# A change to a kernel

A Trainium2 kernel in raw Bass. Each change is traced through the code before it is run; then its result is given, and at the end why.

## The inputs

The reference program's inputs, by name, type and shape:

~~~text
x: float32 [8, 256, 128]
ctx_768: float32 [8, 256, 96]
L0_xattn_W_Q: float32 [128, 128]
L0_xattn_W_K: float32 [96, 128]
L0_xattn_W_V: float32 [96, 128]
L0_xattn_W_O: float32 [128, 128]
L0_xattn_ln_lat_g: float32 [128]
L0_xattn_ln_lat_b: float32 [128]
L0_xattn_ln_in_g: float32 [96]
L0_xattn_ln_in_b: float32 [96]
L0_ffn_W_r: float32 [128, 128]
L0_ffn_W_k: float32 [128, 128]
L0_ffn_W_v: float32 [128, 128]
L0_ffn_mu_r: float32 [128]
L0_ffn_mu_k: float32 [128]
L1_xattn_Wq: float32 [128, 128]
L1_xattn_bq: float32 [128]
L1_xattn_Wk: float32 [96, 128]
L1_xattn_bk: float32 [128]
L1_xattn_Wv: float32 [96, 128]
L1_xattn_bv: float32 [128]
L1_xattn_W1: float32 [128, 256]
L1_xattn_b1: float32 [256]
L1_xattn_W2: float32 [256, 128]
L1_xattn_b2: float32 [128]
L1_ffn_router_w: float32 [8, 128]
L1_ffn_w_gate: float32 [8, 256, 128]
L1_ffn_w_up: float32 [8, 256, 128]
L1_ffn_w_down: float32 [8, 128, 256]
L2_xattn_Wq: float32 [128, 128]
L2_xattn_bq: float32 [128]
L2_xattn_Wk: float32 [96, 128]
L2_xattn_bk: float32 [128]
L2_xattn_Wv: float32 [96, 128]
L2_xattn_bv: float32 [128]
L2_xattn_Wo: float32 [128, 128]
L2_xattn_bo: float32 [128]
L2_ffn_ln_g: float32 [128]
L2_ffn_ln_b: float32 [128]
L2_ffn_rW: float32 [128, 8]
L2_ffn_rb: float32 [8]
L2_ffn_W1: float32 [8, 128, 256]
L2_ffn_b1: float32 [8, 256]
L2_ffn_W2: float32 [8, 256, 128]
L2_ffn_b2: float32 [8, 128]
L3_xattn_ln1_g: float32 [128]
L3_xattn_ln1_b: float32 [128]
L3_xattn_ln2_g: float32 [96]
L3_xattn_ln2_b: float32 [96]
L3_xattn_Wq: float32 [128, 128]
L3_xattn_bq: float32 [128]
L3_xattn_Wk: float32 [96, 128]
L3_xattn_bk: float32 [128]
L3_xattn_Wv: float32 [96, 128]
L3_xattn_bv: float32 [128]
L3_xattn_Wo: float32 [128, 128]
L3_xattn_bo: float32 [128]
L3_ffn_gate_w: float32 [8, 128]
L3_ffn_w1: float32 [8, 128, 128]
L3_ffn_w2: float32 [8, 128, 128]
L3_ffn_w3: float32 [8, 128, 128]
L3_ffn_w1s: float32 [1, 128, 128]
L3_ffn_w2s: float32 [1, 128, 128]
L3_ffn_w3s: float32 [1, 128, 128]
~~~

## The kernel

This version passes the check below. Parts that the changes do not touch are left out, as marked.

~~~python
from contextlib import ExitStack
import math
import concourse.bass as bass
from concourse import mybir
import numpy as np
F32 = mybir.dt.float32
BF16 = mybir.dt.bfloat16
I32 = mybir.dt.int32
ALU = mybir.AluOpType
ACT = mybir.ActivationFunctionType
AX = mybir.AxisListType.X
P = 128
B = 8
T = 256
D = 128
C = 96
NT = B * T // P
EPS = 1e-5
NBLK = 4
BLK = B * T // NBLK
BT = BLK // P
# ... lines 22 to 30 left out
PACKS = {
    "consts": [("ident", 128), ("index", 8), ("upper", 128), ("iota", 128), ("earlier", 64), ("fulls", 8)],
# ... lines 33 to 39 left out
    "att3": [("wq", 128), ("wk", 128), ("wv", 128), ("bq", 1), ("bk", 1), ("bv", 128), ("wo", 128), ("bo", 128),
# ... lines 41 to 49 left out
SORTED = ("moe1", "moe3")
EXPERT = {"moe1": 768, "moe3": 384}
PART = {"moe1": (range(0, 8), range(8, NT)), "moe3": (range(0, 6), range(6, 12), range(12, NT))}
NORMED = {"moe1": (range(0, 8), range(8, 14), range(14, NT)), "moe3": PART["moe3"]}
# ... lines 54 to 57 left out
TILES = {s: tuple(part_tiles(tiles) for tiles in PART[s]) for s in SORTED}
PART_AT = {s: tuple(sum(TILES[s][:g]) for g in range(len(PART[s]))) for s in SORTED}
ALL_TILES = {s: sum(TILES[s]) for s in SORTED}
MOST_TILES = max(ALL_TILES.values())
MOST_TOKENS = max(len(tiles) for s in SORTED for tiles in PART[s])
# ... lines 63 to 65 left out
SORT_STEPS = {"stats": ((-1, 3), (2, 3)), "rstd": ((-1, 4), (2, 4)), "norm": ((-1, 8), (2, 6)), "logits": (-1, 15),
              "top": (0, 1), "exp": (0, 2), "first": (0, 4), "second": (0, 6), "mark": (0, 8), "rank": (0, 9),
              "place": (0, 11), "weigh": (1, 12), "load": (2, 6)}
TURN_STEPS = ((-1, 10), (-1, 12), (2, 13), (2, 15))
TURNED_STEPS = ((-1, 11), (-1, 13), (3, 0), (3, 1))
SEND_FROM = 14
ZERO_STEPS = range(-14, -2)
# ... lines 73 to 84 stand in the diff
IN_FLIGHT = 3
REGISTERS = 3
SEND_TILE = 5
FETCH_TILE = 25
ROW_BEATS = {8: [1, 2, 3, 4, 4, 5, 5, 6], 16: [1 + u for u in range(16)]}
# ... lines 90 to 99 left out
MIX_BEATS = {"stats": (5, 5), "rstd": (6, 6), "norm": (7, 10), "turn": (3, 5), "turned": (4, 6), "rk": (6, 10), "gate": (7, 11),
             "gated": (5, 6), "mixed": (6, 7)}
CHAIN = ("turn", "finish", "turn_o", "ot", "proj", "hid", "proj2", "residual")
CHAIN_BEATS = {8: (1, 2, 4, 5, 6, None, None, 7), 16: (1, 2, 4, 5, 6, 7, 9, 10)}
H = HEADS
PER_BATCH = {s: (1, 8) for s in ATT}
PER_MIX = {"ffn0": (1, 8)}
ALL_ATT = {s: (1, 8) for s in (*ATT, "att3")}
AT_ONCE = ("moe1", "moe2", "att3", "moe3")
GROUPS = {s: PART[s] if s in SORTED else (range(0, NT - BT), range(NT - BT, NT)) for s in ("moe1", "moe2", "att3", "moe3")}
# ... lines 110 to 112 left out
PER_PART = {s: (len(PART[s]), 1) for s in SORTED}
CHUNKED = {s: (len(CHUNKS[s]), 1) for s in SORTED}
EVENTS = {
# ... lines 116 to 120 left out
    "zt_psum": {**PER_BATCH, **{s: (4, 1) for s in AT_ONCE}, **CHUNKED, "att3": (8, 1)},
    "zt_ready": {**PER_BATCH, **{s: (4, 1) for s in AT_ONCE}, **CHUNKED, "att3": (8, 1)},
    "x_plus": {"moe2": (2, 1)},
    "x_updated": {**ALL_ATT, "moe2": (8, 4), "moe3": (1, 4)},
    "joined": {s: (NT, 1) for s in SORTED},
# ... lines 126 to 133 left out
    "xb_ready": {s: (1, 8) for s in ("att1", "att2", "att3")},
# ... lines 135 to 164 left out
    "s_psum": {"att3": (1, 8)},
    "smax_ready": {"att3": (1, 8)},
    "nbias_ready": {"att3": (1, 8)},
    "p_ready": {"att3": (1, 8)},
    "rden_ready": {"att3": (1, 8)},
    "pt_psum": {"att3": (1, 8)},
    "pt_ready": {"att3": (1, 8)},
    "pv_psum": {"att3": (1, 8)},
    "logits_psum": {s: (len(GROUPS[s]), 1) for s in MOE},
    "route_steps": {s: (n, 1) for s, n in ROUTE_STEPS.items()},
    "route_exp_in": {s: (len(GROUPS[s]), 1) for s in MOE},
    "route_exp": {s: (len(GROUPS[s]), 1) for s in MOE},
# ... lines 177 to 221 left out
def build(nc, args, out):
    counts = Counts()
    done = counts.done
    with ExitStack() as ctx:
# ... lines 226 to 299 left out
        shared_gate, shared_h = (stack[2][:, :, :, :].rearrange("p h a t -> p (h a t)").bitcast(F32)
# ... lines 301 to 312 left out
        place = sb("place", [P, 2, MOST_TOKENS])
# ... lines 314 to 336 left out
        gathered = [nc.dram_tensor(f"gathered_{g}", (TILES["moe1"][g] * P, D), F32, kind="Internal").ap() for g in range(2)]
        averaged = {(s, g): nc.dram_tensor(f"outputs_{s}_{g}", (TILES[s][g] * P, D), F32, kind="Internal").ap()
                    for s in SORTED for g in range(len(PART[s]))}
# ... lines 340 to 348 left out
        def max_chain(link):
            return lambda s: [row_beats(s)[-1] + MAX_CHAIN[H[s]]["split turn copy".split().index(link)]]
        def head_number(s, a, u):
            return B * sum(H[t] for t in ATT[:ATT.index(s)]) + a * H[s] + u
# ... lines 353 to 358 left out
        def buf(s, b):
            return (B * ATT.index(s) + b) % 3
# ... lines 361 to 375 left out
        def due(flow, step, u, role, beats):
            tail, total = step[0], B * len(FLOWS[flow])
            lag, at = "pmad".index(role), 0
# ... lines 379 to 391 left out
        def chain(link):
            def beats(s):
                k = CHAIN_BEATS[H[s]][CHAIN.index(link)]
# ... lines 395 to 421 left out
        def turn_event(s, i):
            return 4 if s == "att3" and i == 3 else i
        def context_event(i):
            return 4 + i if i else 3
# ... lines 426 to 432 stand in the diff
            n = B * ATT.index(s) + b - back
            return (ATT[n // B], n % B) if n >= 0 else None
        def valid(b):
            return 0 <= b < B
        def wait(eng, name, stage, b, k=None):
            value = done(name, stage, b, k)
            if isinstance(value, int) and value <= 0:
                return
            eng.wait_ge(sem[name], value)
        def before(stage):
            names = [s for s in STAGES if s != "ffn0"]
            return names[names.index(stage) - 1] if names.index(stage) else None
        def after(stage):
            return STAGES[STAGES.index(stage) + 1]
        def wait_x(eng, stage):
            prev = before(stage)
            if prev:
                eng.wait_ge(sem["x_updated"], done("x_updated", prev, 99))
        def uses(s, b):
            return [st for st in ATT for i in range(B)
                    if buf(st, i) == buf(s, b) and (ATT.index(st), i) <= (ATT.index(s), b)]
# ... lines 454 to 459 left out
        def part_of(s, j):
            return [g for g in range(len(PART[s])) if j >= PART_AT[s][g]][-1]
        def table_of(s, g):
            return gathered[g % 2]
        def serial(s, j):
            return sum(ALL_TILES[t] for t in SORTED[:SORTED.index(s)]) + j
        def ring(s, j, n):
            return serial(s, j) % n, 16 * (serial(s, j) // n + 1)
        def loads_of(s):
            heads, j = [], 0
            while j < ALL_TILES[s]:
                alone = j + 1 in (*PART_AT[s], ALL_TILES[s]) or serial(s, j) % AHEAD == AHEAD - 1
# ... lines 472 to 474 left out
        def arrival(s, j):
            head = [h for h, _ in loads_of(s) if h <= j][-1]
            i = serial(s, head) % AHEAD
            same = [h for t in SORTED[:SORTED.index(s) + 1] for h, _ in loads_of(t)
                    if serial(t, h) % AHEAD == i and serial(t, h) <= serial(s, head)]
            return i, 16 * len(same)
        def sending(s, t, k):
            n = (SORTED.index(s) * NT + t) * 2 + k
            return n % IN_FLIGHT, 16 * (n // IN_FLIGHT + 1)
        def sends_of(s, t, i):
            return 16 * len(range(i, (SORTED.index(s) * NT + t) * 2, IN_FLIGHT))
        def fetched(s, t, k):
            n = (SORTED.index(s) * NT + t) * 2 + k
            return n % BACK, 16 * (n // BACK + 1)
        def wait_outputs(eng, s, g):
            for j in range(PART_AT[s][g] + TILES[s][g] - KEPT, PART_AT[s][g] + TILES[s][g]):
# ... lines 491 to 498 left out
        def _(sp):
# ... lines 500 to 510 left out
            for s in ("moe1", "att2", "att3"):
                sp.dma_start(pack[s][:, 0:cols[s]], args[s]).then_inc(loaded[s], 16)
            def load_tile(s, j):
                g, (i, landed) = part_of(s, j), ring(s, j, AHEAD)
                if j == PART_AT[s][g]:
# ... lines 516 to 520 left out
                if j + n > AHEAD:
                    wait(sp, "taken_psum", s, 0, j + n - 1 - AHEAD)
                at = (j - PART_AT[s][g]) * P
                sp.dma_start(taken[:, i:i + n, :], table_of(s, g)[at:at + n * P, :].rearrange("(n p) d -> p n d", p=P))\
                    .then_inc(taken_in[i], 16)
            def clear_rows(n):
                s = "moe1"
                count = ALL_TILES[s] // len(ZERO_STEPS) + 1
                for g in range(len(PART[s])):
# ... lines 530 to 580 left out
            sp.wait_ge(sem["x_updated"], done("x_updated", "moe2", 99))
            sp.dma_start(pack["moe3"][:, 0:cols["moe3"]], args["moe3"]).then_inc(loaded["moe3"], 16)
            pass_tiles("moe3")
            for blk in range(NBLK):
                wait(sp, "x_updated", "moe3", blk)
                wait(sp, "joined", "moe3", 0, (blk + 1) * BT - 1)
                sp.dma_start(out.rearrange("(n p) d -> p n d", p=P)[:, blk * BT:(blk + 1) * BT, :],
                             x_sb[:, blk * BT:(blk + 1) * BT, :]).then_inc(stored, 16)
            sp.wait_ge(stored, 16 * NBLK)
        @block.vector
        def _(dve):
# ... lines 592 to 599 left out
            def take_stats(s, n, context):
# ... lines 601 to 603 left out
                if s == "att2":
                    wait(dve, "joined", before(s), 0, 2 * n + 1)
# ... lines 606 to 631 left out
            def stats_all(s, g, tiles):
                if tiles[-1] == NT - 1:
                    wait_x(dve, s)
                elif before(s) in MOE:
                    wait(dve, "x_updated", before(s), tiles[-1] // BT, E - 1)
                else:
                    wait(dve, "x_updated", before(s), tiles[-1] // 2)
# ... lines 639 to 648 left out
            def apply_all(s, g, tiles):
                wait(dve, "moments_ready", s, 0, g)
                wait(dve, "rstd_ready", s, 0, g)
                wait(dve, "zt_psum", before(s), 99)
                for t in tiles:
                    last = dve.tensor_scalar(z[:, t, :], x_sb[:, t, :], moments[:, t, 0:1], rstd[:, 0, t:t + 1],
                                             ALU.subtract, ALU.mult)
                    if t in [chunk[-1] for chunk in chunks_of(s)]:
                        last.then_inc(sem["z_ready"], 1)
            def plus_norm(s, g):
                tiles = GROUPS[s][g]
                wait(dve, "zt_psum", s, 0, tiles[-1] // BT)
# ... lines 661 to 676 left out
            def residual(s, d):
# ... lines 678 to 682 left out
                dve.tensor_tensor(x_sb[:, 2 * d:2 * d + 2, :],
                                  ps[:, ND, 2 * D:4 * D].rearrange("p (t c) -> p t c", t=2), base, ALU.add)\
                    .then_inc(sem["x_updated"], 1)
# ... lines 686 to 788 left out
            def mix_take_stats(f):
                s = "ffn0"
                wait(dve, "x_updated", "att0", f)
# ... lines 792 to 817 left out
            def batch_stats(b, last_of=None):
                wait(dve, "x_updated", "att3", b)
# ... lines 820 to 824 left out
            def single_head():
# ... lines 826 to 829 left out
                for step in range(B + 2):
# ... lines 831 to 865 left out
                    if valid(d):
                        wait(dve, "proj_psum", s, d)
                        wait(dve, "xb_ready", s, d)
                        dve.tensor_tensor(x_sb[:, 2 * d:2 * d + 2, :], ps[:, 6, 0:2 * D].rearrange("p (t c) -> p t c", t=2),
                                          xb[:, :, :], ALU.add).then_inc(sem["x_updated"], 1)
# ... lines 871 to 895 left out
            def route_logits(s, g):
                chain, over, idx, lgg, rtg, rsg, wg = router_of(s, g)
                lp = logits_at(s, GROUPS[s][g]).rearrange("p (n e) -> p n e", e=E)
                wait(dve, "logits_psum", s, 0, g)
                if s == "moe2":
                    rb = par(s, "rb").unsqueeze(1).to_broadcast([P, len(GROUPS[s][g]), E])
                    chain(dve.tensor_tensor(lgg, lp, rb, ALU.add))
                else:
                    chain(dve.tensor_copy(lgg, lp))
                chain(dve.tensor_reduce(rsg[0], lgg, AX, ALU.max))
                dve.tensor_tensor(rtg[0], lgg, over(rsg[0]), ALU.subtract).then_inc(sem["route_exp_in"], 1)
            def route_pick(s, g, rounds=(0, 1), piece=None):
                chain, over, idx, e_all, rtg, rsg, wg = router_of(s, g)
                for r in rounds:
                    src = e_all if r == 0 else rtg[0]
                    if piece != 1:
                        if r == 0:
                            wait(dve, "route_exp", s, 0, g)
                            chain(dve.tensor_reduce(rsg[0], e_all, AX, ALU.add))
                            chain(dve.reciprocal(rsg[3], rsg[0]))
                        chain(dve.tensor_reduce(rsg[1], src, AX, ALU.max))
                        chain(dve.tensor_tensor(rtg[1], src, over(rsg[1]), ALU.is_equal))
                    if piece != 0:
                        chain(dve.tensor_tensor(rtg[1], rtg[1], idx, ALU.mult))
                        chain(dve.tensor_reduce(rsg[2], rtg[1], AX, ALU.min))
                        chain(dve.tensor_tensor(rtg[2 - r], over(rsg[2]), idx, ALU.is_equal))
                        if r == 0:
                            chain(dve.scalar_tensor_tensor(out=rtg[0], in0=rtg[2], scalar=-2.0, in1=e_all,
                                                           op0=ALU.mult, op1=ALU.add))
            def route_weights(s, g):
                chain, over, idx, e_all, rtg, rsg, wg = router_of(s, g)
                chain(dve.tensor_tensor(rtg[2], rtg[2], rtg[1], ALU.add))
                chain(dve.tensor_tensor(rtg[2], rtg[2], e_all, ALU.mult))
                if s == "moe3":
                    dve.tensor_tensor(wg, rtg[2], over(rsg[3]), ALU.mult).then_inc(sem["weights_ready"], 1)
                else:
                    chain(dve.tensor_tensor(rtg[2], rtg[2], over(rsg[3]), ALU.mult))
                    chain(dve.tensor_reduce(rsg[0], rtg[2], AX, ALU.add))
                    if s == "moe2":
                        chain(dve.tensor_scalar(rsg[0], rsg[0], 1e-8, None, ALU.max))
                    chain(dve.reciprocal(rsg[1], rsg[0]))
                    dve.tensor_tensor(wg, rtg[2], over(rsg[1]), ALU.mult).then_inc(sem["weights_ready"], 1)
                assert s in SORTED or steps_taken[s] == (g + 1) * ROUTE_STEPS[s] // 2
                assert s in SORTED or steps_taken["moe1"] == ROUTE_STEPS["moe1"], steps_taken
                wait(dve, "weights_ready", s, 0, g)
            def mark_picks(s, g):
                chain, over, idx, e_all, rtg, rsg, wg = router_of(s, g)
                if g:
                    wait(dve, "ranks_psum", s, 0, g - 1)
                n = len(GROUPS[s][g])
                dve.tensor_copy(picks[:, 0, 0:n, :], rtg[2])
                dve.tensor_tensor(picks16[:, 0:n, :], rtg[2], rtg[1], ALU.add).then_inc(sem["picked"], 1)
                chain(dve.tensor_copy(picks[:, 1, 0:n, :], rtg[1]))
            def place_tokens(s, g, part):
                chain, over, idx, e_all, rtg, rsg, wg = router_of(s, g)
                tiles, at = GROUPS[s][g], lists_of(s)
                n, ts = len(tiles), slice(tiles[0], tiles[-1] + 1)
# ... lines 953 to 956 left out
                ends = flat(at, 2048 + 320, TILES[s][g], E)
                ended = flat(at, 2048 + 560, TILES[s][g])
                if part == 0:
# ... lines 960 to 968 left out
                if part == 1:
# ... lines 970 to 972 left out
                    chain(dve.tensor_reduce(place[:, :, 0:n], each, AX, ALU.add))
                    dve.tensor_copy(placed[:, :, ts], place[:, :, 0:n]).then_inc(sem["placed_ready"], 1)
                if part == 2:
                    chain(dve.tensor_tensor(each, picked, wg.unsqueeze(1).to_broadcast([P, 2, n, E]), ALU.mult))
                    chain(dve.tensor_reduce(share[:, :, ts], each, AX, ALU.add))
                if part == 3:
                    chain(dve.tensor_tensor(full[:, 2, :], full[:, 0, :], full[:, 1, :], ALU.add))
                    chain(dve.tensor_tensor(ends, full[:, 2, :].unsqueeze(1).to_broadcast([P, TILES[s][g], E]),
                                            par("consts", "iota")[:, 0:TILES[s][g]].unsqueeze(2).to_broadcast([P, TILES[s][g], E]),
                                            ALU.is_le))
                    chain(dve.tensor_reduce(ended, ends, AX, ALU.add))
                    dve.tensor_scalar(expert_at[:, PART_AT[s][g]:PART_AT[s][g] + TILES[s][g]], ended, float(E - 1), float(EXPERT[s]),
                                      ALU.min, ALU.mult).then_inc(sem["experts_ready"], 1)
            def scale_rows(s, g):
                tiles = GROUPS[s][g]
                ts = slice(tiles[0], tiles[-1] + 1)
                for k in range(2):
                    last = dve.tensor_tensor(rows_of[:, k, ts, :], z[:, ts, :],
                                             share[:, k, ts].unsqueeze(2).to_broadcast([P, len(tiles), D]), ALU.mult)
                last.then_inc(sem["rows_scaled"], 1)
            def join_outputs(s, t):
                for k in range(2):
# ... lines 995 to 1001 stand in the diff
                        last = dve.scalar_tensor_tensor(out=x_sb[:, t, :], in0=back[:, n, :], scalar=share[:, k, t:t + 1],
                                                        in1=x_sb[:, t, :], op0=ALU.mult, op1=ALU.add)
                    if k == 0:
                        router_of(s, 0)[0](last)
                last.then_inc(sem["joined"], 1)
            def beside_tile(s, j):
                at = SORT_BEATS
                if j == at["top"]:
                    route_logits(s, 1)
                if j in at["first"]:
                    route_pick(s, 1, (0,), at["first"].index(j))
                if j == at["second"][0]:
                    route_pick(s, 1, (1,))
                if j == at["mark"]:
                    mark_picks(s, 1)
                if j == at["weigh"]:
                    route_weights(s, 1)
                if j in at["place"]:
                    place_tokens(s, 1, at["place"].index(j))
                if j == at["place"][2]:
                    place_tokens(s, 1, 3)
                if j in JOIN_TILES:
                    join_outputs(s, JOIN_TILES.index(j))
# ... lines 1025 to 1069 stand in the diff
                assert steps_taken[s] == ROUTE_STEPS[s], steps_taken
            def multiply_shared(s, blk):
                wait(dve, "shared_gate", s, blk)
                dve.tensor_tensor(shared_h[:, blk, :], ps[:, shared_banks(blk)[1], :], shared_gate[:, blk, :], ALU.mult)\
# ... lines 1074 to 1079 stand in the diff
            def beside_last_tiles(e):
                first = EARLY[0]
                if e == 0:
                    dve.wait_ge(loaded[first], 16)
                    take_stats(first, 0, False)
# ... lines 1085 to 1088 left out
            def sorted_tiles(s):
                tiles, w = ALL_TILES[s], EXPERT[s] // 3
                for j in range(-2, tiles + 1):
                    if 0 <= j + 1 < tiles:
                        i = (j + 1) % 2
                        dve.wait_ge(sem["gate_done"], done("gate_done", s, 0, j + 1))
                        dve.wait_ge(sem["ht_psum"], done("ht_psum", s, 0, j - 1)) if j >= 1 else None
                        dve.tensor_tensor(hidden[:, i, 0:w], ps[:, i, w:2 * w], gate_of[:, i, 0:w], ALU.mult)\
                            .then_inc(sem["h_ready"], 1)
                    if 0 <= j - 1:
                        i, landed = ring(s, j - 1, KEPT)
                        dve.wait_ge(sem["y_psum"], done("y_psum", s, 0, j - 1))
                        if landed > 16:
                            dve.wait_ge(y_out[i], landed - 16)
                        dve.tensor_copy(y_kept[:, i, :], ps[:, 4, 0:D]).then_inc(sem["y_ready"], 1)
                    beside_tile(s, j) if s == "moe1" else beside_late_tile(s, j)
            def add_bias_of_block(i):
                s = "moe2"
                wait(dve, "bias_psum", s, 0, i)
                wait(dve, "x_updated", s, 0, i + 2)
                xs = x_sb[:, i * BT:(i + 1) * BT, :]
                dve.tensor_tensor(xs, xs, ps[:, 6, :].rearrange("p (t c) -> p t c", t=BT), ALU.add)\
                    .then_inc(sem["bias_added"], 1)
                wait(dve, "bias_added", s, 0, i)
            def beside_first_block(s, e):
                if e == 1:
                    plus_norm(s, 1)
                    route_logits(s, 1)
                if e == 3:
                    route_pick(s, 1)
                if e == 4:
                    route_weights(s, 1)
                if s == "moe2" and e >= 4:
                    add_bias_of_block(e - 4)
            def add_y(s, blk, e):
                wait(dve, "y_psum", s, blk, e)
                wait(dve, "x_updated", s, blk, e - 1)
                for t in range(BT):
                    xt = x_sb[:, bass.ds(blk * BT + t, 1), :].rearrange("p a d -> p (a d)")
                    w = weights[:, bass.ds(blk * BT + t, 1), e:e + 1].rearrange("p a d -> p (a d)")
                    last = dve.scalar_tensor_tensor(out=xt, in0=ps[:, 4 + e % 2, t * D:(t + 1) * D],
                                                    scalar=w, in1=xt, op0=ALU.mult, op1=ALU.add)
                last.then_inc(sem["x_updated"], 1)
            def block_of(s, blk, first=False, final=False):
                for e in range(E):
                    if first and e == 0:
                        route_logits(s, 0)
                        route_pick(s, 0)
                        route_weights(s, 0)
# ... lines 1138 to 1143 left out
                    if final and s == "moe2" and e == 1:
                        stats_all("att3", 0, GROUPS["att3"][0])
                    if final and s == "moe2" and e == 3:
                        apply_all("att3", 0, GROUPS["att3"][0])
            def experts(s):
                dve.wait_ge(loaded[s], 16)
                if s == "moe1":
                    stats_all(s, len(NORMED[s]) - 1, NORMED[s][-1])
                    apply_all(s, len(NORMED[s]) - 1, NORMED[s][-1])
                    sorted_tiles(s)
# ... lines 1154 to 1158 left out
                apply_all(s, 1, GROUPS[s][1])
                plus_norm(s, 0)
                block_of(s, 0, True)
                with dve.Fori(1, NBLK - 1) as blk:
                    block_of(s, blk)
                block_of(s, NBLK - 1, final=True)
                add_y(s, NBLK - 1, E - 1)
            for s in STAGES:
# ... lines 1167 to 1170 left out
                elif s == "att3":
# ... lines 1172 to 1175 left out
        def _(pool):
            pool.wait_ge(const_ready, 1)
            def make_rstd_all(s, g, tiles):
                wait(pool, "moments_ready", s, 0, g)
                wait(pool, "z_ready", before(s), 99)
                wait(pool, "x_plus", "moe2", 99) if s == "att3" else None
# ... lines 1182 to 1205 left out
            def add_bias(s, d):
                wait(pool, "mixed", "ffn0", 99) if s == "att1" and d == B - 1 else None
                wait(pool, "x_updated", s, d - 1)
                wait(pool, "joined", "moe1", 0, 2 * d + 1) if s == "att2" else None
# ... lines 1210 to 1296 left out
            def send_row(s, g, t, k):
# ... lines 1298 to 1301 left out
                    wait(pool, "placed_ready", s, 0, g)
                if landed > 16:
                    pool.wait_ge(sent[i], landed - 16)
                if s == "moe3":
# ... lines 1306 to 1312 stand in the diff
                    done_heads = SEND_FROM + 2 * n - COL_BEAT[16]
                    wait(pool, "cols_psum", "att" + s[3:], B - 2 + done_heads // 16, done_heads % 16)
                at = bass.IndirectOffsetOnAxis(ap=placed[:, k, t:t + 1], axis=0)
                row = rows_of[:, k, t, :] if s == "moe3" else z[:, t, :]
                pool.indirect_dma_start(table_of(s, g), at, row, None).then_inc(sent[i], 16)
            def fetch_output(s, t, k):
                g = [t in tiles for tiles in GROUPS[s]].index(True)
# ... lines 1320 to 1322 left out
                if landed > 16:
                    at = 2 * (t - BACK // 2) + k
                    wait(pool, "joined", s, 0, at // 2)
# ... lines 1326 to 1329 left out
                if s == "moe3" and LATE_FETCHES[g] is not None:
                    at = LATE_FETCHES[g] + 2 * (t - GROUPS[s][g][0]) + k
                    wait(pool, "taken_psum", s, 0, min(at, ALL_TILES[s] - 1))
                if s == "moe1" and t < 2 * FETCHED_EARLY:
                    wait(pool, "taken_psum", s, 0, min(FETCH_TILE + 2 * t + k, ALL_TILES[s] - 1))
                at = bass.IndirectOffsetOnAxis(ap=placed[:, k, t:t + 1], axis=0)
                pool.indirect_dma_start(back[:, n, :], None, averaged[s, g], at).then_inc(back_in[n], 16)
            def sorted_tiles(s):
                make_rstd_all(s, len(NORMED[s]) - 1, NORMED[s][-1])
                for t in GROUPS[s][1]:
                    for k in range(2):
                        send_row(s, 1, t, k)
                for t in range(2 * FETCHED_EARLY):
                    for k in range(2):
                        fetch_output(s, t, k)
                    if t == 5:
                        make_rstd(EARLY[0], 0, False)
            def late_parts(s):
# ... lines 1348 to 1350 left out
                make_rstd_all(s, 2, PART[s][2])
# ... lines 1352 to 1358 left out
            for s in STAGES:
# ... lines 1360 to 1364 left out
                if s == "moe1":
                    sorted_tiles(s)
# ... lines 1367 to 1370 left out
                else:
                    make_rstd_all(s, 0, GROUPS[s][0])
                    make_rstd_all(s, 1, GROUPS[s][1])
                    for d in range(B):
                        if d == B // 2:
                            make_rstd_all("moe3", 0, PART["moe3"][0])
                        if d == B - 1:
                            make_rstd_all("moe3", 1, PART["moe3"][1])
                        add_bias(s, d)
        @block.scalar
        def _(act):
            act.wait_ge(const_ready, 1)
            def copy_turned(s, p):
# ... lines 1384 to 1386 left out
                if s == "att0":
                    wait(act, "v_psum", s, p - 1)
                    nc.scalar.activation(dst, ps[:, TURN, 0:T], ACT.Identity, bias=par(s, "xb"), scale=par(s, "xg"))
                    last = nc.scalar.activation(ct[:, 0, :], ps[0:C, TURN, T:2 * T], ACT.Identity, bias=par(s, "cb", C),
                                                scale=par(s, "cg", C))
# ... lines 1392 to 1394 left out
            def copy_all(s, chunks=range(4)):
                if chunks[0] == 0:
                    act.wait_ge(loaded[s], 16)
                for i in chunks:
                    wait(act, "zt_psum", s, 0, turn_event(s, i))
                    if s in MOE:
                        wait(act, "qk_psum", before(s), chunks_of(s)[i][-1] // 2 if s == "moe3" else 99)
                    chunk = chunks_of(s)[i]
                    dst = zt[:, chunk[0] // 2:chunk[-1] // 2 + 1, 1:1 + T]
                    src = ps[:, turn_bank(s, i), 0:len(chunk) * P].rearrange("p (b t) -> p b t", t=T)
                    if s in ("moe2", "att3"):
                        last = nc.scalar.activation(dst, src, ACT.Identity, bias=par(s, "xb"), scale=par(s, "xg"))
                    else:
                        last = nc.scalar.activation(dst, src, ACT.Copy)
                    last.then_inc(sem["zt_ready"], 1)
# ... lines 1410 to 1413 left out
            def fill_ones(i):
                ones = stack[i][MAXROW:MAXROW + 3, :, 1, :].bitcast(F32)
                half = neghalf[MAXROW:MAXROW + 3, 0, 0:1].unsqueeze(2).to_broadcast([3, 16, T // 2])
                nc.scalar.activation(ones, half, ACT.Copy, scale=-2.0 * TWO_ONES).then_inc(maxrow_ones, 1)
            def beat(flow, step, u):
# ... lines 1419 to 1435 left out
                if u == mix_at("turned", heads) and f2 is not None:
                    wait(act, "val_psum", "ffn0", f2)
                    wait(act, "gated", "ffn0", f2 - 1)
                    nc.scalar.activation(val, ps[:, TURN, T:2 * T], ACT.Copy, scale=0.5).then_inc(sem["val_ready"], 1)
# ... lines 1440 to 1446 left out
                for st, b, h in due(flow, step, u, "a", column_beats):
                    i = slot(st, b, h)
                    scale = float(D // H[st]) ** -0.5
# ... lines 1450 to 1502 left out
            def copy_max(s, m):
                wait(act, "maxt_psum", s, m)
                if (s, m) != ("att0", 0):
                    prev_s, prev_b = (s, m - 1) if m else (ATT[ATT.index(s) - 1], B - 1)
# ... lines 1507 to 1510 left out
            def route_exp(s, g):
                ts = slice(GROUPS[s][g][0], GROUPS[s][g][-1] + 1)
                wait(act, "route_exp_in", s, 0, g)
                nc.scalar.activation(lg[:, ts, :], rt[0][:, ts, :], ACT.Exp).then_inc(sem["route_exp"], 1)
# ... lines 1515 to 1518 left out
            def beside_first_block(s, e):
                if e == 0:
                    route_exp(s, 0)
                    copy_all(s, range(3, 4))
                if e == 2:
                    route_exp(s, 1)
                if 3 <= e < 3 + NBLK:
                    copy_weights(s, e - 3)
            def single_head():
                s = "att3"
                scale = float(D) ** -0.5
                for step in range(B + 2):
                    p, m, d = step, step - 1, step - 2
                    if valid(p):
                        if p % 2 == 0:
                            wait(act, "zt_psum", s, 0, context_event(p // 2))
                            wait(act, "v_psum", s, p - 1)
                            nc.scalar.activation(ct[:, :, :], ps[0:C, 7, :].rearrange("p (b t) -> p b t", b=2),
                                                 ACT.Identity, bias=par(s, "cb", C), scale=par(s, "cg", C))\
# ... lines 1538 to 1547 left out
                    if valid(m):
                        wait(act, "smax_ready", s, m)
                        nc.scalar.activation(nbias[:, :], negmax[:, :, 0:1].rearrange("p t h -> p (t h)"), ACT.Copy,
                                             scale=scale).then_inc(sem["nbias_ready"], 1)
                        wait(act, "nbias_ready", s, m)
                        wait(act, "pt_psum", s, m - 1)
                        for t in range(2):
                            last = nc.scalar.activation(prob[:, t, :], ps[:, 2, t * T:(t + 1) * T], ACT.Exp,
                                                        bias=nbias[:, t:t + 1], scale=scale,
                                                        accum_out=den3[:, m % 2, t:t + 1])
                        last.then_inc(sem["p_ready"], 1)
                    if step == 6:
                        copy_all("moe3", range(2))
                    if step == 9:
                        copy_all("moe3", range(2, 4))
# ... lines 1563 to 1566 left out
                    if step == 0:
                        copy_all(s, range(3, 4))
                    if step == 6:
                        route_exp("moe3", 0)
# ... lines 1571 to 1579 left out
            def sorted_tiles(s):
                tiles, w = ALL_TILES[s], EXPERT[s] // 3
                for j in range(-2, tiles):
                    if 0 <= j + 2 < tiles:
                        act.wait_ge(sem["taken_psum"], done("taken_psum", s, 0, j + 2))
                        act.wait_ge(sem["up_psum"], done("up_psum", s, 0, j)) if j >= 0 else None
                        nc.scalar.activation(taken_t[:, j % 2, :], ps[:, 2, 0:P], ACT.Copy).then_inc(sem["taken_ready"], 1)
                    if 0 <= j + 1 < tiles:
                        i = (j + 1) % 2
                        act.wait_ge(sem["up_psum"], done("up_psum", s, 0, j + 1))
                        act.wait_ge(sem["h_ready"], done("h_ready", s, 0, j - 1)) if j >= 1 else None
                        nc.scalar.activation(gate_of[:, i, 0:w], ps[:, i, 0:w], ACT.Silu).then_inc(sem["gate_done"], 1)
                    if 0 <= j:
                        act.wait_ge(sem["ht_psum"], done("ht_psum", s, 0, j))
# ... lines 1594 to 1601 stand in the diff
                    if j == SORT_BEATS["exp"]:
                        route_exp(s, 1)
                    if j in EARLY_TILES:
                        beside_last_tiles(EARLY_TILES.index(j))
# ... lines 1606 to 1614 stand in the diff
                    .then_inc(sem["shared_gate"], 1)
            def block_of(s, blk, first=False, final=False):
                for e in range(E):
                    for c in range(2):
                        k = 2 * e + c
# ... lines 1620 to 1625 left out
                    if final and s == "moe2" and 5 <= e < 8:
                        copy_all("att3", range(e - 5, e - 4))
            def experts(s):
                block_of(s, 0, True)
                with act.Fori(1, NBLK - 1) as blk:
                    block_of(s, blk)
                block_of(s, NBLK - 1, final=True)
            for s in STAGES:
# ... lines 1634 to 1638 left out
                if s == "att3":
                    single_head()
                elif s == "moe1":
                    sorted_tiles(s)
# ... lines 1643 to 1647 left out
        def _(pe):
            pe.wait_ge(const_ready, 1)
            def turn(s, p):
# ... lines 1651 to 1657 left out
            def turn_all(s, chunks=range(4)):
                for i in chunks:
                    wait(pe, "z_ready", s, 0, i)
                    if i == 2 and s not in SORTED:
                        wait(pe, "zt_ready", s, 0, 0)
                    if s == "moe1" and i == 1:
                        wait(pe, "zt_ready", s, 0, 0)
                    if s == "moe3" and i in (1, 3):
                        wait(pe, "zt_ready", s, 0, i - 1)
                    for k, t in enumerate(chunks_of(s)[i]):
                        last = pe.transpose(ps[:, turn_bank(s, i), k * P:(k + 1) * P], z[:, t, :], ident)
                    last.then_inc(sem["zt_psum"], 1)
            def logits(s, g):
                pe.wait_ge(loaded[s], 16)
                wait(pe, "zt_ready", s, 0, last_chunk(s, g))
                for t in GROUPS[s][g]:
                    last = pe.matmul(logits_at(s, [t]), zt[:, t // 2, 1 + (t % 2) * P:1 + (t % 2 + 1) * P],
                                     par(s, "router"), start=True, stop=True)
                last.then_inc(sem["logits_psum"], 1)
            def turn_weights(s, i):
                wait(pe, "weights_ready", s, 0, 0 if i < NBLK - 1 else 1)
                if i and wt_bank(s, i) == wt_bank(s, i - 1):
                    wait(pe, "wt_ready", s, 0, i - 1)
                for t in range(BT):
                    last = pe.transpose(ps[0:E, wt_bank(s, i), t * P:(t + 1) * P], weights[:, i * BT + t, :], ident)
                last.then_inc(sem["wt_psum"], 1)
            def biases(s, i):
                wait(pe, "wt_ready", s, 0, i)
                wait(pe, "bias_added", s, 0, i - 1) if i else wait(pe, "zt_ready", s, 0)
                for t in range(BT):
                    last = pe.matmul(ps[:, 6, t * D:(t + 1) * D], wt[:, (i * BT + t) * P:(i * BT + t + 1) * P],
                                     par(s, "b2", E), start=True, stop=True)
                last.then_inc(sem["bias_psum"], 1)
            def beside_first_block(s, e):
                if e == 0:
                    logits(s, 0)
                    turn_all(s, range(3, 4))
                if e == 1:
                    logits(s, 1)
                if 3 <= e < 3 + NBLK:
# ... lines 1698 to 1757 left out
            def turn_averages(s, d):
                wait(pe, "nd_ready", s, d)
                wait(pe, "x_updated", s, d - 1) if d or before(s) not in SORTED else None
# ... lines 1761 to 1887 left out
            def single_head():
# ... lines 1889 to 1895 left out
                for step in range(B + 2):
# ... lines 1897 to 1940 left out
                    if step == 8:
                        rank_tokens("moe3", 0)
                    if valid(d):
                        wait(pe, "ot_ready", s, d - 1)
                        turn_o(s, d, 5)
                        wait(pe, "x_updated", s, d - 1)
                        project_o(s, d, 6)
                    if step == 0:
                        turn_all(s, range(3, 4))
                    if step == 6:
                        logits("moe3", 0)
                    if step == 9:
                        wait(pe, "placed_ready", "moe3", 0, 0)
                        logits("moe3", 1)
            def down(s, blk, e):
# ... lines 1956 to 1960 left out
                wait(pe, "x_updated", s, blk, e - 2)
                for t in range(BT):
# ... lines 1963 to 1968 left out
            def beside_last_tiles(e):
                first = EARLY[0]
                if e == 2:
                    pe.wait_ge(loaded[first], 16)
                    turn(first, 0)
                for u in EARLY_BEATS[e]:
                    beat(first, next(steps_of(first)), u)
                if e == E - 1:
                    wait(pe, "qk_ready", first, 0)
                    turn(first, 1)
            def rank_tokens(s, g):
                n = len(GROUPS[s][g])
                wait(pe, "picked", s, 0, g)
                ranks = ranks_at(s, g)
                pe.matmul(ranks[:, 0:n, :], upper16[:, :], picks16[:, 0:n, :], start=True, stop=False, skip_group_check=True)
                for back_by in range(1, n + 1):
                    last = pe.matmul(ranks[:, back_by:n + 1, :], ones16[:, :], picks16[:, 0:n + 1 - back_by, :], start=False,
                                     stop=(back_by == n), skip_group_check=True)
                last.then_inc(sem["ranks_psum"], 1)
            weights_at = {}
            def load_experts(s, tiles):
                g = part_of(s, tiles.start)
                if tiles.start == PART_AT[s][g]:
                    pe.wait_ge(sem["experts_ready"], done("experts_ready", s, 0, g))
                found = nc.values_load_multi_w_load_instructions(
                    expert_at[0:1, tiles], [mybir.EngineType.PE], min_val=0, max_val=(E - 1) * EXPERT[s],
                    skip_runtime_bounds_check_because="the program takes the smaller of it and the last expert")[1]
                weights_at.update(zip(range(tiles.start, tiles.stop), found))
            def sorted_tiles(s):
                tiles, w = ALL_TILES[s], EXPERT[s] // 3
                for j in range(-2, tiles + 2):
                    if 0 <= j + 2 < tiles:
# ... lines 2001 to 2004 left out
                        pe.transpose(ps[:, 2, 0:P], taken[:, i, :], ident).then_inc(sem["taken_psum"], 1)
                    if 0 <= j + 1 < tiles:
# ... lines 2007 to 2011 left out
                        if j + 1 + REGISTERS < tiles:
                            load_experts(s, slice(j + 1 + REGISTERS, j + 2 + REGISTERS))
# ... lines 2014 to 2019 left out
                    if 0 <= j - 1 < tiles:
                        pe.wait_ge(sem["ht_ready"], done("ht_ready", s, 0, j - 1))
                        pe.wait_ge(sem["y_ready"], done("y_ready", s, 0, j - 2)) if j >= 2 else None
                        at = weights_at[j - 1]
                        for c in range(w // P):
                            last = pe.matmul(ps[:, 4, 0:D], turned[:, (j - 1) % 2, c * P:(c + 1) * P],
                                             par(s, "experts")[:, bass.ds(at + (2 * w + c * D), D)], start=(c == 0),
# ... lines 2027 to 2035 stand in the diff
                    if j == SORT_BEATS["logits"]:
                        logits(s, 1)
                    if j == SORT_BEATS["rank"]:
                        rank_tokens(s, 1)
# ... lines 2040 to 2061 stand in the diff
                rhs = zt[:, 2 * blk:2 * blk + 2, 1:1 + T]
                pe.matmul(ps[:, shared_banks(blk)[0], :], w1, rhs, start=True, stop=True)
                pe.matmul(ps[:, shared_banks(blk)[1], :], w3, rhs, start=True, stop=True).then_inc(sem["shared_psum"], 1)
            def close_shared(s, blk):
                wait(pe, "shared_h", s, blk)
                for t in range(BT):
                    last = pe.matmul(ps[:, shared_banks(blk)[2], t * D:(t + 1) * D], shared_h[:, blk, t * P:(t + 1) * P],
                                     par(s, "shared")[:, 2 * P:3 * P], start=True, stop=True)
                last.then_inc(sem["shared_y"], 1)
            def block_of(s, blk, first=False, final=False):
                for e in range(E):
# ... lines 2073 to 2085 left out
                    if final and s == "moe2" and 4 <= e < 7:
                        turn_all("att3", range(e - 4, e - 3))
            def experts(s):
                block_of(s, 0, True)
                with pe.Fori(1, NBLK - 1) as blk:
                    block_of(s, blk)
                block_of(s, NBLK - 1, final=True)
                down(s, NBLK - 1, E - 1)
            for s in STAGES:
# ... lines 2095 to 2103 left out
                elif s == "att3":
                    single_head()
                elif s == "moe1":
                    sorted_tiles(s)
# ... lines 2108 to 2111 left out
def columns(inputs):
    f = {k: np.asarray(a) for k, a in inputs.items()}
# ... lines 2114 to 2134 left out
    got["consts"] = {"ident": np.eye(P, dtype=np.float32), "index": row(np.arange(E, dtype=np.float32) - E),
# ... lines 2136 to 2167 left out
    for s, names in PACKS.items():
        a = np.zeros((P, sum(w for _, w in names)), np.float32)
        at = 0
        for name, w in names:
            part = got[s][name]
# ... lines 2173 to 2190 left out
~~~

## The check

Each version is built for the chip and then run in the instruction-level simulator with its race detector on. The run must end, and the outputs must be finite and agree with the reference within bounds. A version can fail by a data race, a semaphore race, a deadlock, NaN or inf, wrong values, a read of memory that it has not written, or a refusal by the build. The simulator fills memory that was never written with NaN and refuses most reads of bytes that still belong to an earlier tile.

## Change 1, to the kernel above

~~~diff
--- before.py
+++ after.py
@@ -73,12 +73,13 @@
 ZEROINGS = len(ZERO_STEPS) + 1
 SORT_BEATS = {"turn": -1, "logits": 0, "top": 1, "exp": 1, "first": (2, 3), "second": (4, 4), "mark": 5, "rank": 5,
               "place": (6, 7, 9), "weigh": 8}
-LATE_BEATS = {"turn": 1, "logits": 2, "top": 3, "exp": 3, "first": (4, 5), "second": (6, 7), "mark": 8, "rank": 8,
-              "place": (10, 11), "weigh": 12, "scale": 13, "load": 14}
-SHARED_EARLY = 3
-LATE_JOINS = {28: 0, 30: 1, 32: 2, 34: 3, 36: 4, 38: 5, 47: 6, 49: 7, 51: 8}
-LATE_SENDS = (None, 2, 15)
-LATE_FETCHES = (23, 42, None)
+LATE_BEATS = {1: {"first": (0, 1), "second": (2, 3), "mark": 4, "rank": 4, "weigh": 5, "place": (6, 7), "scale": 8, "load": 9},
+              2: {"norm": 9, "turn": 10, "logits": 11, "top": 12, "exp": 12, "first": (13, 14), "second": (15, 16), "mark": 17,
+                  "rank": 17, "weigh": 18, "place": (19, 20), "scale": 21, "load": 22}}
+LATE_JOINS = {34: 0, 36: 1, 38: 2, 40: 3, 42: 4, 44: 5, 47: 6, 49: 7, 51: 8}
+LATE_SENDS = (None, 10, 23)
+LATE_FETCHES = (28, 42, None)
+SHARED_EARLY = 2
 EARLY_TILES = (33, 34, 36, 37, 39, 41, 43, 45)
 JOIN_TILES = (30, 31, 33, 34, 35, 37, 39, 40)
 FETCHED_EARLY = 4
@@ -426,7 +427,7 @@
         def wt_bank(s, i):
             return SIDE
         def shared_banks(blk):
-            return (0, 1, 6) if blk == 1 else (2, 3, 4)
+            return (0, 1, 6) if blk % 2 else (2, 3, 4)
         def mix_at(what, heads):
             return MIX_BEATS[what][heads == 16]
         def batch_before(s, b, back):
@@ -995,7 +996,7 @@
                     n, landed = fetched(s, t, k)
                     dve.wait_ge(back_in[n], landed)
                     if s == "moe3" and k == 0:
-                        wait(dve, "x_updated", s, t // BT)
+                        wait(dve, "x_updated", s, t // BT) if t // BT < SHARED_EARLY or t >= len(LATE_JOINS) else None
                     if s == "moe3":
                         last = dve.tensor_tensor(x_sb[:, t, :], back[:, n, :], x_sb[:, t, :], ALU.add)
                     else:
@@ -1025,45 +1026,39 @@
                 if j in EARLY_TILES:
                     beside_last_tiles(EARLY_TILES.index(j))
             def beside_late_tile(s, j):
-                at, g = LATE_BEATS, len(PART[s]) - 1
-                if j == at["top"]:
-                    route_logits(s, g)
-                if j in at["first"]:
-                    route_pick(s, g, (0,), at["first"].index(j))
-                if j in at["second"]:
-                    route_pick(s, g, (1,), at["second"].index(j))
-                if j == at["mark"]:
-                    mark_picks(s, g)
-                if j in at["place"]:
-                    place_tokens(s, g, at["place"].index(j))
-                if j == at["weigh"]:
-                    route_weights(s, g)
-                if j == at["scale"]:
-                    place_tokens(s, g, 2)
-                    scale_rows(s, g)
-                if j == at["load"]:
-                    place_tokens(s, g, 3)
+                for g, at in LATE_BEATS.items():
+                    if j == at.get("norm"):
+                        apply_all(s, g, PART[s][g])
+                    if j == at.get("top"):
+                        route_logits(s, g)
+                    if j in at["first"]:
+                        route_pick(s, g, (0,), at["first"].index(j))
+                    if j in at["second"]:
+                        route_pick(s, g, (1,), at["second"].index(j))
+                    if j == at["mark"]:
+                        mark_picks(s, g)
+                    if j == at["weigh"]:
+                        route_weights(s, g)
+                    if j in at["place"]:
+                        place_tokens(s, g, at["place"].index(j))
+                    if j == at["scale"]:
+                        place_tokens(s, g, 2)
+                        scale_rows(s, g)
+                    if j == at["load"]:
+                        place_tokens(s, g, 3)
                 if j in LATE_JOINS:
                     join_outputs(s, LATE_JOINS[j])
             def late_parts(s):
                 batch_stats(B - 1, 2)
                 multiply_shared(s, 0)
+                multiply_shared(s, 1)
                 route_logits(s, 1)
-                multiply_shared(s, 1)
                 add_shared(s, 0)
-                route_pick(s, 1)
-                mark_picks(s, 1)
+                add_shared(s, 1)
+                sorted_tiles(s)
                 multiply_shared(s, 2)
-                add_shared(s, 1)
-                route_weights(s, 1)
-                for part in range(3):
-                    place_tokens(s, 1, part)
-                scale_rows(s, 1)
+                multiply_shared(s, 3)
                 add_shared(s, 2)
-                place_tokens(s, 1, 3)
-                apply_all(s, 2, PART[s][2])
-                sorted_tiles(s)
-                multiply_shared(s, 3)
                 add_shared(s, 3)
                 for t in range(len(LATE_JOINS), NT):
                     join_outputs(s, t)
@@ -1074,6 +1069,8 @@
                     .then_inc(sem["shared_h"], 1)
             def add_shared(s, blk):
                 wait(dve, "shared_y", s, blk)
+                early = min((blk + 1) * BT, len(LATE_JOINS)) - 1
+                wait(dve, "joined", s, 0, early) if blk >= SHARED_EARLY and early >= blk * BT else None
                 xs = x_sb[:, blk * BT:(blk + 1) * BT, :]
                 dve.tensor_tensor(xs, xs, ps[:, shared_banks(blk)[2], :].rearrange("p (t c) -> p t c", t=BT), ALU.add)\
                     .then_inc(sem["x_updated"], 1)
@@ -1306,7 +1303,7 @@
                     if n == 0:
                         wait(pool, "rows_scaled", s, 0, g)
                     if g:
-                        wait(pool, "taken_psum", s, 0, max(LATE_SENDS[g] + n, (TILES[s][0] - 1) * (g - 1)))
+                        wait(pool, "taken_psum", s, 0, min(LATE_SENDS[g] + n, PART_AT[s][g] - 2))
                 elif g:
                     wait(pool, "taken_psum", s, 0, SEND_TILE + n)
                 else:
@@ -1594,8 +1591,8 @@
                         act.wait_ge(sem["y_psum"], done("y_psum", s, 0, j - 2)) if j >= 2 else None
                         nc.scalar.activation(turned[:, j % 2, 0:w], ps[:, 3, 0:w], ACT.Copy).then_inc(sem["ht_ready"], 1)
                     if s == "moe3":
-                        copy_all(s, range(4, 5)) if j == LATE_BEATS["turn"] else None
-                        route_exp(s, len(PART[s]) - 1) if j == LATE_BEATS["exp"] else None
+                        copy_all(s, range(4, 5)) if j == LATE_BEATS[2]["turn"] else None
+                        route_exp(s, 2) if j == LATE_BEATS[2]["exp"] else None
                         continue
                     if j == SORT_BEATS["turn"]:
                         copy_all(s, [len(CHUNKS[s]) - 1])
@@ -1606,9 +1603,10 @@
             def late_parts(s):
                 for blk in range(SHARED_EARLY):
                     silu_shared(s, blk)
-                    route_exp(s, 1) if blk == 0 else None
+                route_exp(s, 1)
                 sorted_tiles(s)
-                silu_shared(s, 3)
+                for blk in range(SHARED_EARLY, NBLK):
+                    silu_shared(s, blk)
             def silu_shared(s, blk):
                 wait(act, "shared_psum", s, blk)
                 nc.scalar.activation(shared_gate[:, blk, :], ps[:, shared_banks(blk)[0], :], ACT.Silu)\
@@ -2027,9 +2025,10 @@
                                              stop=(c == w // P - 1))
                         last.then_inc(sem["y_psum"], 1)
                     if s == "moe3":
-                        turn_all(s, range(4, 5)) if j == LATE_BEATS["turn"] else None
-                        logits(s, len(PART[s]) - 1) if j == LATE_BEATS["logits"] else None
-                        rank_tokens(s, len(PART[s]) - 1) if j == LATE_BEATS["rank"] else None
+                        turn_all(s, range(4, 5)) if j == LATE_BEATS[2]["turn"] else None
+                        logits(s, 2) if j == LATE_BEATS[2]["logits"] else None
+                        for g in LATE_BEATS:
+                            rank_tokens(s, g) if j == LATE_BEATS[g]["rank"] else None
                         continue
                     if j == SORT_BEATS["turn"]:
                         turn_all(s, [len(CHUNKS[s]) - 1])
@@ -2040,22 +2039,18 @@
                     if j in EARLY_TILES:
                         beside_last_tiles(EARLY_TILES.index(j))
             def late_parts(s):
-                for blk in range(SHARED_EARLY):
-                    if blk == 1:
-                        wait(pe, "x_updated", "att3", B - 1)
-                    if blk == 2:
-                        wait(pe, "shared_h", s, 0)
-                    open_shared(s, blk)
-                    if blk:
-                        close_shared(s, blk - 1)
-                rank_tokens(s, 1)
+                open_shared(s, 0)
+                wait(pe, "x_updated", "att3", B - 1)
+                open_shared(s, 1)
+                close_shared(s, 0)
+                close_shared(s, 1)
+                load_experts(s, slice(0, REGISTERS))
                 wait(pe, "x_updated", s, 0)
-                close_shared(s, 2)
-                load_experts(s, slice(0, REGISTERS))
-                wait(pe, "x_updated", s, 2)
                 sorted_tiles(s)
                 wait(pe, "y_ready", s, 0)
+                open_shared(s, 2)
                 open_shared(s, 3)
+                close_shared(s, 2)
                 close_shared(s, 3)
             def open_shared(s, blk):
                 w1, w3 = (par(s, "shared")[:, i * P:(i + 1) * P] for i in range(2))
~~~

### Trace

1. Hunks in order.
 - Constants: `LATE_BEATS` becomes a table for parts 1 and 2. `LATE_JOINS`, `LATE_SENDS`, `LATE_FETCHES` change, and `SHARED_EARLY` is 2.
 - `shared_banks`: odd blocks use (0,1,6), even blocks (2,3,4).
 - `join_outputs`: the `x_updated` wait is now conditional.
 - DVE `beside_late_tile` and `late_parts`: routing of part 1, the normalisation of part 2 and shared blocks 2 and 3 move.
 - `add_shared`: new `joined` wait.
 - Pool `send_row`: new `taken_psum` bound.
 - ACT: new beats, `route_exp(s, 1)` after both silus, blocks 2 and 3 after the tiles.
 - PE: two ranks in the loop; `late_parts` loses the `x_updated` 2 wait, and blocks 2 and 3 come after the tiles.

2. Sizes. `PART["moe3"]` is tiles 0-5, 6-11, 12-15. `part_tiles` is left out. Two picks per token plus padding for 8 experts gives about 2n+7, so 19, 19, 15 and `PART_AT` (0, 19, 38), 53 in all. This agrees with the last join beat, 51. It remains an inference.

3. Shared blocks before the tiles, PSUM. PE opens block 0 (banks 2,3), waits `x_updated` att3 B-1, and opens block 1 (0,1). `close_shared(0)` waits `shared_h` 0 and writes bank 4; `close_shared(1)` waits `shared_h` 1 and writes bank 6. The att3 residual read bank 6, and the `x_updated` att3 wait covers it. Then the tiles write banks 0-4. Banks 0,1 were read by the silu and multiply of block 1, closed by `shared_h` 1; banks 2,3 by `shared_h` 0; bank 4 by `wait(pe, "x_updated", s, 0)`. Does the dropped wait on `x_updated` 2 matter? It guarded block 2's bank 4, no longer in use here, and bank 6 of block 1. The printed tile code does not write bank 6, and anything later in it for ranks or logits follows a DVE signal issued after `add_shared(1)` in DVE's FIFO.

4. Does `route_logits(s, 1)` now race with `close_shared(1)`? Before, `multiply_shared(1)` came after `route_logits`, so `shared_h` 1 ordered the logits read before bank 6 was written. Now it does not. If `logits_at` lay in bank 6, this would be a bank conflict. `logits_at` is left out. Evidence: in `single_head`, `logits("moe3", 0)` at step 6 follows `project_o(s, d, 6)` with no wait for the DVE read of bank 6. The passing code could not hold logits in bank 6 without a PE write against that DVE read. The same reasoning excludes bank 4, which old `close_shared(0)` wrote beside `route_logits`. Logits therefore lie elsewhere as far as printed lines show.

5. Cycle before the loop? DVE: multiply 0, multiply 1, `route_logits(1)`, add 0, add 1. ACT: silu 0, silu 1, then `route_exp(1)`, which needs `route_exp_in` 1. PE's logits 1 was issued in att3 step 9. PE waits `experts_ready` 0 and `x_updated` 0, both without need of a tile. No cycle.

6. Part 1 routing in the loop. DVE j=0,1 first pick, 2,3 second, 4 `mark_picks`. PE at j=4 has issued transpose 6, gate/up 5 and y 3 before `rank_tokens(s, 1)` waits `picked`. DVE at j=4 needs `gate_done` 5 and `y_psum` 3, both from before that point, so it reaches the mark. Placing at 6,7 reads ranks. `route_weights` at 5 overwrites `rtg[2]`, but `mark_picks` already copied both picks under chained steps, and `place_tokens` takes `wg` only in part 2, at j=8. Expert list at 9; PE loads register 19 at j=15. That is in time.

7. Part 2. DVE j=9 `apply_all(s, 2, ...)` waits `moments_ready` 2 (from `batch_stats(B - 1, 2)`) and `rstd_ready` 2. Could Pool be stuck in part 1 sends before `make_rstd_all(s, 2, ...)`? Old DVE waited `rstd_ready` 2 before any tile, while old part 1 sends waited on tiles 2 and up; had Pool sent first, the passing version would have hung. So the rstd comes first. PE turns chunk 4 at j=10 after `z_ready`; ACT copies at 10; logits at 11 wait `zt_ready`. DVE top at 12, ACT exp at 12, DVE pick at 13; mark and rank 17, place 19,20, scale 21, load 22. PE needs the list at j=34. `picks16` reuse at 17 is guarded by `wait(dve, "ranks_psum", s, 0, g - 1)`. The rank psum of part 1 was read at j=6-7, before `z_ready` chunk 4 and `picked` 2, so later PE writes are ordered.

8. Sends. Part 1: `min(10 + n, 17)`, n=0..11, so tiles 10..17. Part 2: 23..30, bounded by 36. Table `gathered[0]` is reused by part 2; tile 18 must have been loaded, and 23 exceeds 18, so the dropped `max` is covered. Deadlock? SP's load of tile 19 waits for part 1 sends, which wait on transpose 17. Loads 17 and 18 precede load 19, and PE transposes 17 at the head of j=15, having needed `y_ready` 12. Could SP, blocked at load 19, withhold stores that `y_out` needs? DVE's copy of tile 12 needs the store of 12-KEPT. moe1's last send waits tile 20 with its boundary at 23, and passes; the new margin is one tile smaller. AHEAD, KEPT and `pass_tiles` are left out, so this stays open but looks sound for a store lag near AHEAD.

9. Fetches. Part 0: tiles 28..39. If Pool fetched part 0 before sending part 2, the wait on tile 39 would need tile 38, which needs those sends: a hang. Lines 1352-1358 are left out. A loop of sends for both parts followed by one of fetches fits the old beats (sends up to 22, fetches from 23), and then 23..30 precede 28... with no cycle. Join 0 at j=34 needs 28,29; join 5 at 44 needs 39; joins 6,7,8 at 47,49,51 need at most 43,45,47. All are already transposed.

10. Joins against shared adds on `x_sb`. Joins 0-7 wait `x_updated` 0 or 1. Join 8 has t//BT=2 and t<9, so no wait; it comes before `add_shared(2)`, which computes early=min(12,9)-1=8 and waits `joined` 8. For block 3, early=8<12, no wait, and no tile of 12-15 is joined yet. Joins 9-11 wait `x_updated` 2, joins 12-15 wait 3. A missing same-engine semaphore would be unsafe, since the Trainium skill's VectorE page says the drain does not make read-after-write safe; here each pair has one. `apply_all` at j=9 reads tiles 12-15 before any add touches them, as required for values. Output stores wait both signals.

11. After the tiles. PE waits `y_ready`, opens 2 (banks 2,3) and 3 (banks 0,1), closes to 4 and 6. Banks 0-3's readers are closed by `h_ready`, `taken_ready` and `ht_ready`; bank 4 by `y_ready`; bank 6 by DVE order before `y_ready`. ACT and DVE take blocks 2 then 3 in event order. `shared_gate[:, blk, :]` gives each block its own columns. Block 3's zt was covered by logits 2. Step totals are unchanged, since the same chained calls are made.

12. Weighing. No fault is certain. The open risks are a hang from Pool's hidden order or the tighter SP/send margin, and a bank conflict at `route_logits(s, 1)`. The riskiest new access is join 8 before its shared add, closed by `wait(dve, "joined", s, 0, early)`. The forecast is a pass, with deadlock the likeliest failure.

Verdict before the run: it passes the check (chance of passing: 72 in 100).

### Result

The version passed the check.

## Why change 1 passed

A near version deadlocked:

~~~text
DeadlockException: Deadlock detected!
simulate(): machine quiescent with 39 timeline(s) still parked — deadlock:
  core 0 I-13901: parked on SemWait { wait: SyncWait { sync_type: semaphore, id: 185, ant_name: Some("shared_h"), wait_mode: sem_ge_imm, wait_value: Some(2), wait_reg: None }, receive_overhead_ns: 29 }
  core 0 I-3650: parked on SemWait { wait: SyncWait { sync_type: semaphore, id: 184, ant_name: Some("shared_gate"), wait_mode: sem_ge_imm, wait_value: Some(2), wait_reg: None }, receive_overhead_ns: 7 }
[cut]
~~~

From that version to this one:

~~~diff
--- before.py
+++ after.py
@@ -1604,5 +1604,5 @@
                 for blk in range(SHARED_EARLY):
                     silu_shared(s, blk)
-                    route_exp(s, 1) if blk == 0 else None
+                route_exp(s, 1)
                 sorted_tiles(s)
                 for blk in range(SHARED_EARLY, NBLK):
~~~

It holds because ACT's `late_parts` issues `silu_shared` for both early blocks before `route_exp(s, 1)`. The change moves DVE's `route_logits(s, 1)` behind `multiply_shared(s, 1)`. `route_exp` waits for `route_exp_in`, which that `route_logits` increments. `multiply_shared(s, 1)` waits for `shared_gate`, which the silu of block 1 increments.

The near version kept `route_exp(s, 1) if blk == 0 else None` inside the loop, between the two silus. ACT then waits for DVE's logits, while DVE waits for the silu queued behind that wait: a cycle of two.

The message fits. I-3650 is parked on `shared_gate` with wait value 2, likely DVE's multiply of block 1. I-13901 is parked on `shared_h` with wait value 2, likely PE's `close_shared(s, 1)`, a victim waiting for that multiply. The printed part does not show ACT's own parked wait.

In the kernel before the change the same in-loop line was safe, because DVE called `route_logits(s, 1)` before `multiply_shared(s, 1)`.

The deciding rule comes from the code, with the PSUM page's statement that the ScalarE and VectorE queues are strict FIFO.

On a chip. No chip run of this version is shown, and a pass in the simulator leaves that open.

The trace in hindsight. The forecast was right. Step 5 decided it: it lists DVE's order and "silu 0, silu 1, then `route_exp(1)`, which needs `route_exp_in` 1", the order that the near version broke. The ranges recount: sends 10 to 17 and 23 to 30, fetches 28 to 39, register loads at j=15 and j=34.

Step 2 infers the tile counts. Steps 4, 8 and 9 rest on left-out lines: the logits bank, the load and store lag, and Pool's order. The pass settles these doubts for the simulator only. Step 12 names join 8 as the riskiest access; the nearer danger was the ACT order that step 5 had closed.

To carry over. When a change reorders two producer calls on one in-order engine, list the waits of the partner engine in its own issue order and check that neither the call that gives each value awaited, nor any call queued before it on its engine, needs something queued behind that wait.
